# A change to a kernel

A Trainium2 kernel in raw Bass. Each change is traced through the code before it is run; then its result is given, and at the end why.

## The inputs

From the reference program:

~~~python
kernel_name = 'mk_flamingo_gated_d1_seqx_r4_d4fdd2'
~~~

The reference program's inputs, by name, type and shape:

~~~text
x: float32 [1, 2048, 256]
ctx_1024: float32 [1, 1601, 256]
g_xattn: float32 [1]
g_ffn: float32 [1]
L0_ffn_gate_w: float32 [256, 8]
L0_ffn_gate_b: float32 [8]
L0_ffn_expert_w: float32 [8, 256, 512]
L0_ffn_expert_b: float32 [8, 512]
L0_ffn_out_w: float32 [512, 256]
L0_ffn_out_b: float32 [256]
~~~

## The kernel

This version passes the check below. Parts that the changes do not touch are left out, as marked.

~~~python
from contextlib import ExitStack
import concourse.bass as bass
from concourse import mybir
ALU = mybir.AluOpType
ACT = mybir.ActivationFunctionType
F32 = mybir.dt.float32
F16 = mybir.dt.float16
I32 = mybir.dt.int32
AX_X = mybir.AxisListType.X
P = 128
BANK = 512
LN2 = 0.6931471805599453
PROB_SHIFT = 10 * LN2
CTX_SCALE = 2.0 ** 16
C_UNSCALE = 2.0 ** -16
W_SCALE = 2.0 ** 8
M_SCALE = 2.0 ** -8
OUT_UNSCALE = 2.0 ** -8
EPS = 1e-5
def bass_flamingo_gated_block(
    nc: bass.Bass,
    x: bass.AP,
# ... lines 23 to 33 left out
):
    _, T, D = x.shape
    S = ctx_rows.shape[1]
    NE, H, _ = expert_wt.shape
    O = out_w.shape[1]
    NT = T // P
    NS = -(-S // P)
    NF = S // P
    REST = S - NF * P
    SPARE = P - REST
    LEFT = REST - SPARE
    KD = D // P
    KH = H // P
    NC = T // BANK
    WS = 2
    NU = NE * KD
    WU = 4
    XG = 4
    NX = NT // XG
    POOL_T = T - BANK
    NSL = NT + NE - 1
    ROW = D + 3
    R_RS, R_NMR, R_ID = D, D + 1, D + 2
    ID_BITS = 3
    GROUP = 8
    WORDS = -(-NSL // GROUP)
    NOBODY = 1 << 20
    REGION = P + T
    EMPTY0 = NE * REGION
    assert 0 < LEFT and REST + LEFT <= P
    assert KD == 2 and NC == 4 and NS == NF + 1 and NF % 2 == 0 and D == O == 256 and NE == 1 << ID_BITS
    def below(i, n):
        return isinstance(i, int) and i < n
    with ExitStack() as stack:
        def sb(name, shape, dt):
            return stack.enter_context(nc.sbuf_tensor(name, shape, dt))
        def sem(name):
            return stack.enter_context(nc.semaphore(name))
# ... lines 72 to 77 left out
        wT = prob[:, :, :].rearrange("p b t -> p (b t)").bitcast(F16)[:, 0:WU * 2 * KH * P].rearrange(
            "p (u s c d) -> p u s c d", u=WU, s=2, c=KH)
        yT_hi = sb("yT_hi", [P, KD, T], F16)
        yT_lo = sb("yT_lo", [P, KD, T], F16)
        fold_hi, fold_lo = yT_hi, yT_lo
        cT_hi = sb("cT_hi", [P, NS, D], F16)
        cT_lo = sb("cT_lo", [P, NS, D], F16)
        ctxn_hi, ctxn_lo = cT_hi, cT_lo
        p_hi = sb("p_hi", [P, NS, T], F16)
        p_lo = sb("p_lo", [P, NS, T], F16)
        ow = p_lo[:, NF, :].bitcast(F32).rearrange("p (c o) -> p c o", c=KH)
        wT_late = [p[:, NF - KH:NF, :] for p in (p_hi, p_lo)]
        srt = p_lo[:, :, :].rearrange("p j t -> p (j t)")[:, 0:NSL * ROW * 2].bitcast(F32).rearrange("p (s w) -> p s w", w=ROW)
        srt_id = p_lo[:, :, :].rearrange("p j t -> p (j t)")[:, 0:NSL * ROW * 2].bitcast(I32).rearrange("p (s w) -> p s w", w=ROW)
        bias2 = p_hi[0:2, 0, 0:NE * O]
        assert NSL * ROW * 2 <= (NF - KH) * T and NU - WU <= NT and NU == NT
        stage = sb("stage", [P, KD * S], F32)
        ctxT = stage[:, :].rearrange("p (k s) -> p k s", k=KD)
        ew = stage[:, 0:WS * KH * D].rearrange("p (w c d) -> p w c d", w=WS, c=KH)
        late = ctx[:, :, :].rearrange("p j d -> p (j d)")
        y2 = late[:, 0:4 * D].rearrange("p (b d) -> p b d", b=4)
        y2T = late[:, 4 * D:8 * D].bitcast(F16).rearrange("p (b s k t) -> p b s k t", b=4, s=2, k=KD)
        bias_f = late[0:NE, 8 * D:9 * D]
        bias_hl = late[0:NE, 9 * D:10 * D].bitcast(F16).rearrange("e (s o) -> e s o", s=2)
        rest = 10 * D
        full = late[:, rest:rest + NE * NT].rearrange("p (e n) -> p e n", e=NE)
        before = late[:, rest + NE * NT:rest + NE * (NT + NE)].rearrange("p (e f) -> p e f", e=NE)
        rest += NE * (NT + NE)
        ended, begun, where = [late[:, rest + n * NSL * NE:rest + (n + 1) * NSL * NE].rearrange("p (s e) -> p s e", e=NE)
                               for n in range(3)]
        empty = sb("empty", [P, ROW], F32)
        empty_id = empty[:, :].bitcast(I32)[:, R_ID:R_ID + 1]
        ow_hi = sb("ow_hi", [P, KH, O], F16)
        ow_lo = sb("ow_lo", [P, KH, O], F16)
        eb = sb("eb", [P, KH, NE], F32)
        eb_hi = sb("eb_hi", [P, KH, NE], F16)
        eb_lo = sb("eb_lo", [P, KH, NE], F16)
        ob = sb("ob", [NE, O], F32)
        gw = sb("gw", [P, KD, NE], F32)
        gw_hi = sb("gw_hi", [P, KD, NE], F16)
        gw_lo = sb("gw_lo", [P, KD, NE], F16)
        gb = sb("gb", [P, NE], F32)
        gates = sb("gates", [P, 2], F32)
        tgates = sb("tgates", [P, 2], F32)
        gscale = sb("gscale", [P, 3], F32)
        ctxn_rest = sb("ctxn_rest", [P, D], F16)
        ctxn = sb("ctxn", [P, D], F32)
        ident = sb("ident", [P, P], F32)
        ones16 = sb("ones16", [P, P], F16)
        lower16 = sb("lower16", [P, P], F16)
        desc = sb("desc", [P, NE], F32)
        count_i = sb("count_i", [P, NSL], I32)
        first_i = sb("first_i", [P, NE], I32)
        where_i = sb("where_i", [P, NSL, NE], I32)
        first = sb("first", [P, NE], F32)
        where0 = sb("where0", [P, NSL, NE], F32)
        id_unit = sb("id_unit", [P, WORDS, GROUP], F32)
        slots = sb("slots", [P, NSL], F32)
        thr = sb("thr", [P, NT], F32)
        earlier = sb("earlier", [P, NE, NE], F32)
        eps = sb("eps", [P, 1], F32)
        spare = sb("spare", [P, 2], F32)
        held = sb("held", [P, 1], F32)
        stat6 = sb("stat6", [P, NT, 6], F32)
        stat2 = sb("stat2", [P, NT, 2], F32)
        sd = sb("sd", [P, NT], F32)
        rs = sb("rs", [P, NT], F32)
        newt = sb("newt", [P, NT], F32)
        nmr = sb("nmr", [P, NT], F32)
        cmax = sb("cmax", [P, NC], F32)
        smax = sb("smax", [P, NS], F32)
        nbias = sb("nbias", [P, NS], F32)
        zsum = sb("zsum", [P, NS], F32)
        rz = sb("rz", [P, NS], F32)
        bstat6 = sb("bstat6", [P, 2, 6], F32)
        bstat2 = sb("bstat2", [P, 2, 2], F32)
        bsd = sb("bsd", [P, 2], F32)
        lg = sb("lg", [P, NE], F32)
        lmax = sb("lmax", [P, 1], F32)
        wsel = sb("wsel", [P, NE], F32)
        wmax = sb("wmax", [P, 1], F32)
        onehot = sb("onehot", [P, NT, NE], F16)
        seen = sb("seen", [P, NT + 1, NE], F16)
        placing = sb("placing", [P, NE], F32)
        place = sb("place", [P, NT], I32)
        tiles = sb("tiles", [P, NE], F32)
        start = sb("start", [P, NE], F32)
        end = sb("end", [P, NE], F32)
        slot_f = sb("slot_f", [P, NSL], F32)
        slot_id = sb("slot_id", [P, WORDS, GROUP], F32)
        slot_ids = sb("slot_ids", [P, WORDS], I32)
        end_row = sb("end_row", [P, NE], F32)
        slot_row = sb("slot_row", [P, NSL], I32)
        ps = stack.enter_context(nc.psum_tensor("ps", [P, 8, BANK], F32))
        C_BANKS, FOLD_BANKS, T_BANKS, G_BANK, R_BANK, BIAS_BANK = (7, 5), (2, 3, 4, 7), (6, 0), 1, 0, 4
        logits_ps = ps[:, G_BANK, 0:NE]
        rank_ps = ps[:, R_BANK, 0:NE]
        count_ps = ps[:, G_BANK, NE:2 * NE]
        sorted_rows = nc.dram_tensor("sorted_rows", [NE * REGION + P, ROW], F32, kind="Internal").ap()
        def sems(text):
            return [sem(name) for name in text.split()]
        x_first = sem("x_first")
        x_loaded = [sem(f"x_loaded{g}") for g in range(NX)]
        ctxT_loaded = [sem(f"ctxT_loaded{g}") for g in range(3)]
        ew_loaded = [sem(f"ew_loaded{w}") for w in range(WS)]
        slot_loaded = [sem(f"slot_loaded{s}") for s in range(NSL)]
        ctx_loaded, small_loaded, ow_loaded, bias_loaded, bias_spread = sems(
            "ctx_loaded small_loaded ow_loaded bias_loaded bias_spread")
        sorted_out, padded, out_stored = sems("sorted_out padded out_stored")
        ident_zeroed, eps_ready, ident_ready, consts_ready, empty_ready, iota_done = sems(
            "ident_zeroed eps_ready ident_ready consts_ready empty_ready iota_done")
        stat6_done, stat2_done, sd_ready, rs_done, nmr_done, y_act, y_pool = sems(
            "stat6_done stat2_done sd_ready rs_done nmr_done y_act y_pool")
        tr_ready, tr_hi_done, tr_lo_done, cT_hi_done, cT_ready = sems(
            "tr_ready tr_hi_done tr_lo_done cT_hi_done cT_ready")
        tanh_done, gscale_ready, w_scaled, w_hi_done, w_ready = sems("tanh_done gscale_ready w_scaled w_hi_done w_ready")
        chunk_ready, cmax_done = sems("chunk_ready cmax_done")
        scores_ready, smax_done, nbias_ready, exp_done, p_hi_ready, p_lo_ready, p_lo_pool_ready = sems(
            "scores_ready smax_done nbias_ready exp_done p_hi_ready p_lo_ready p_lo_pool_ready")
        rz_ready, ctxn_done, ctxn_hi_done, ctxn_ready = sems("rz_ready ctxn_done ctxn_hi_done ctxn_ready")
        bias_acc, bias_step, rest_ready = sems("bias_acc bias_step rest_ready")
        wT_scaled, wT_hi_done, wT_lo_done, fold_ready, fold_hi_done, fold_lo_done = sems(
            "wT_scaled wT_hi_done wT_lo_done fold_ready fold_hi_done fold_lo_done")
        c_ready, x1_done, b6_done, b2_done, bsd_ready, brs_done, bnmr_ready = sems(
            "c_ready x1_done b6_done b2_done bsd_ready brs_done bnmr_ready")
        y2_ready, y2T_ready, y2T_hi_done, y2T_lo_done = sems("y2_ready y2T_ready y2T_hi_done y2T_lo_done")
        logits_ready, lg_done, lmax_done, wsel_done, wmax_done, onehot_ready, seen_ready = sems(
            "logits_ready lg_done lmax_done wsel_done wmax_done onehot_ready seen_ready")
        rank_ready, place_added, place_masked, place_ready = sems("rank_ready place_added place_masked place_ready")
        counts_ready, route_step, slot_ids_ready, slot_row_ready = sems(
            "counts_ready route_step slot_ids_ready slot_row_ready")
        z_act, z_dve, zT_ready, zT_hi_done, zT_lo_done, o_ready, o_done = sems(
            "z_act z_dve zT_ready zT_hi_done zT_lo_done o_ready o_done")
        x_view = x.rearrange("a (p i) d -> p (a i) d", i=NT)
        out_rows = out.rearrange("a t d -> (a t) d")
        ctx_full = ctx_rows[:, 0:NF * P, :].rearrange("a (j p) d -> p (a j) d", p=P)
        ctx_rest = ctx_rows[0, NF * P:S, :]
        ctxT_view = ctx_cols.rearrange("(k p) s -> p k s", p=P)
        CT_CUTS = (0, 2 * P, 8 * P, S)
        def group_io(n):
            src = ps[:, 6 + n % 2, :].rearrange("p (k c) -> p k c", k=KD)
            return src, [t[:, :, 2 * n * P:2 * (n + 1) * P] for t in (yT_hi, yT_lo)]
        NG = NT // 2
        def weights(n, part):
            return wT[:, n, part, :, :] if below(n, WU) else wT_late[part][:, :, bass.ds((n - WU) * P, P)]
        block = stack.enter_context(nc.Block())
        @block.sync
        def _(sp):
            sp.dma_start(xt[:, 0:2, :], x_view[:, 0:2, :]).then_inc(x_first, 16)
            sp.dma_start(xt[:, 2:XG, :], x_view[:, 2:XG, :]).then_inc(x_loaded[0], 16)
            for g in range(1, NX):
                sp.dma_start(xt[:, XG * g:XG * (g + 1), :], x_view[:, XG * g:XG * (g + 1), :]).then_inc(x_loaded[g], 16)
            for g in range(1, 3):
                a, b = CT_CUTS[g:g + 2]
                sp.dma_start(ctxT[:, :, a:b], ctxT_view[:, :, a:b]).then_inc(ctxT_loaded[g], 16)
            sp.dma_start(gates[:, 0:1], g_xattn.rearrange("(a b) -> a b", a=1).broadcast_to([P, 1])).then_inc(small_loaded, 16)
            sp.dma_start(gates[:, 1:2], g_ffn.rearrange("(a b) -> a b", a=1).broadcast_to([P, 1])).then_inc(small_loaded, 16)
            sp.dma_start(gw[:, :, :], gate_w.rearrange("(k p) e -> p k e", p=P)).then_inc(small_loaded, 16)
            sp.dma_start(gb[:, :], gate_b.rearrange("(a e) -> a e", a=1).broadcast_to([P, NE])).then_inc(small_loaded, 16)
            sp.dma_start(eb[:, :, :], expert_bt.rearrange("(c p) e -> p c e", p=P)).then_inc(small_loaded, 16)
            sp.dma_start(ow, out_w.rearrange("(c p) o -> p c o", p=P)).then_inc(ow_loaded, 16)
            sp.dma_start(ctx[:, 0:NF, :], ctx_full).then_inc(ctx_loaded, 16)
            sp.dma_start(ctx[0:REST, NF, :], ctx_rest).then_inc(ctx_loaded, 16)
            sp.dma_start(ob[:, :], out_b.rearrange("(a o) -> a o", a=1).broadcast_to([NE, O])).then_inc(bias_loaded, 16)
            sp.wait_ge(cT_ready, NS)
            def load_expert(e):
                sp.dma_start(ew[:, e % WS, :, :], expert_wt[e].rearrange("(c p) d -> p c d", p=P)).then_inc(ew_loaded[e % WS], 16)
            for e in range(WS):
                load_expert(e)
            sp.wait_ge(p_hi_ready, NS)
            sp.wait_ge(w_ready, KH)
            sp.dma_start(p_hi[REST:P, NF, :], p_hi[0:SPARE, NF, :]).then_inc(rest_ready, 16)
            sp.dma_start(p_lo[REST:REST + LEFT, NF, :], p_hi[SPARE:REST, NF, :]).then_inc(rest_ready, 16)
            sp.wait_ge(ctxn_ready, NS)
            sp.dma_start(ctxn_hi[REST:P, NF, :], ctxn_lo[0:SPARE, NF, :]).then_inc(rest_ready, 16)
            sp.dma_start(ctxn_rest[0:REST, :], ctxn_hi[0:REST, NF, :]).then_inc(rest_ready, 16)
            sp.dma_start(ctxn_rest[REST:REST + LEFT, :], ctxn_lo[SPARE:REST, NF, :]).then_inc(rest_ready, 16)
            for e in range(WS, NE):
                sp.wait_ge(wT_lo_done, KD * (e - WS + 1))
                load_expert(e)
            sp.wait_ge(empty_ready, 2)
            for e in range(NE + 1):
                sp.dma_start(sorted_rows[e * REGION:e * REGION + P, :], empty[:, :]).then_inc(padded, 16)
            sp.wait_ge(bias_step, 4)
            sp.wait_ge(c_ready, NT)
            for h in range(2):
                sp.dma_start(bias2[h:h + 1, :].rearrange("a (e o) -> a e o", e=NE),
                             bias_hl[:, h, :]).then_inc(bias_spread, 16)
            sp.wait_ge(slot_row_ready, 1)
            sp.wait_ge(sorted_out, 16 * NT)
            sp.wait_ge(padded, 16 * (NE + 1))
            for s in range(NSL):
                row = nc.sync.value_load(slot_row[0:1, s:s + 1], min_val=0, max_val=EMPTY0)
                sp.dma_start(srt[:, s, :], sorted_rows[bass.ds(row, P), :]).then_inc(slot_loaded[s], 16)
            sp.wait_ge(out_stored, 16 * NSL)
        @block.gpsimd
        def _(pool):
# ... lines 275 to 279 left out
            def split_columns(j, r):
                hi, lo = [t[:, j, :].rearrange("p (k c) -> p k c", k=KD)[:, :, 0:r] for t in (cT_hi, cT_lo)]
                src = ctxT[:, :, j * P:j * P + r]
                nc.gpsimd.tensor_copy(hi, src).then_inc(cT_hi_done, 1)
                pool.wait_ge(cT_hi_done, j + 1)
                nc.gpsimd.tensor_tensor(lo, src, hi, ALU.subtract).then_inc(cT_ready, 1)
            def norm_tiles(g):
                pool.wait_ge(nmr_done, g + 1)
                for i in range(XG * g + 2, XG * (g + 1)):
                    nc.gpsimd.tensor_scalar(ynorm[:, i, :], xt[:, i, :], rs[:, i:i + 1], nmr[:, i:i + 1],
                                            ALU.mult, ALU.add).then_inc(y_pool, 1)
# ... lines 291 to 303 left out
            def normalise_context(j, b, r):
                hi = ctxn_hi[0:r, bass.ds(j, 1), :].rearrange("p a d -> p (a d)")
                lo = ctxn_lo[0:r, bass.ds(j, 1), :].rearrange("p a d -> p (a d)")
                pool.wait_ge(ctxn_done, j + 1)
                nc.gpsimd.tensor_copy(hi, ctxn[0:r, :]).then_inc(ctxn_hi_done, 1)
                pool.wait_ge(ctxn_hi_done, j + 1)
                nc.gpsimd.tensor_tensor(lo, ctxn[0:r, :], hi, ALU.subtract).then_inc(ctxn_ready, 1)
                pool.wait_ge(p_hi_ready, j + 1)
                nc.gpsimd.tensor_tensor(p_lo[0:r, bass.ds(j, 1), POOL_T:T].rearrange("p a t -> p (a t)"), prob[0:r, b, POOL_T:T],
                                        p_hi[0:r, bass.ds(j, 1), POOL_T:T].rearrange("p a t -> p (a t)"),
                                        ALU.subtract).then_inc(p_lo_pool_ready, 1)
# ... lines 315 to 340 left out
            def split_weight(n, whole, hi, lo):
                nc.gpsimd.tensor_scalar(whole, whole, W_SCALE, None, ALU.mult).then_inc(w_scaled, 1)
                pool.wait_ge(w_scaled, n + 1)
                nc.gpsimd.tensor_copy(hi, whole).then_inc(w_hi_done, 1)
                pool.wait_ge(w_hi_done, n + 1)
                nc.gpsimd.tensor_tensor(lo, whole, hi, ALU.subtract).then_inc(w_ready, 1)
            def split_out_w(c):
                split_weight(c, ow[:, c, :], ow_hi[:, c, :], ow_lo[:, c, :])
# ... lines 349 to 373 left out
            def weight_low(n):
                unit = ew[:, n // KD % WS, :, n % KD * P:(n % KD + 1) * P]
                pool.wait_ge(wT_hi_done, n + 1)
                nc.gpsimd.tensor_scalar(unit, unit, W_SCALE, None, ALU.mult).then_inc(wT_scaled, 1)
                pool.wait_ge(wT_scaled, n + 1)
                nc.gpsimd.tensor_tensor(weights(n, 1), unit, weights(n, 0), ALU.subtract).then_inc(wT_lo_done, 1)
            def scatter(i):
                pool.wait_ge(place_ready, i + 1)
                pool.wait_ge(bnmr_ready, i + 1)
                nc.gpsimd.indirect_dma_start(sorted_rows, bass.IndirectOffsetOnAxis(ap=place[:, i:i + 1], axis=0),
                                             xr[:, i, :], None).then_inc(sorted_out, 16)
            for n in range(NU):
                weight_low(n)
                if n >= 3:
# ... lines 388 to 390 left out
            for s in range(NSL):
                pool.wait_ge(o_done, s + 1)
                nc.gpsimd.indirect_dma_start(out_rows, bass.IndirectOffsetOnAxis(ap=srt_id[:, s, R_ID:R_ID + 1], axis=0),
                                             srt[:, s, 0:D], None, bounds_check=T - 1, oob_is_err=False).then_inc(out_stored, 16)
        @block.scalar
        def _(act):
# ... lines 397 to 399 left out
            def root(g):
                act.wait_ge(stat2_done, XG * (g + 1))
                nc.scalar.activation(sd[:, XG * g:XG * (g + 1)], stat2[:, XG * g:XG * (g + 1), 1], ACT.Sqrt,
                                     bias=eps[:, 0:1]).then_inc(sd_ready, 1)
            def norm_tiles(g):
                act.wait_ge(nmr_done, g + 1)
                for i in range(XG * g, XG * g + 2):
                    nc.scalar.activation(ynorm[:, i, :], xt[:, i, :], ACT.Identity, bias=nmr[:, i:i + 1],
                                         scale=rs[:, i:i + 1]).then_inc(y_act, 1)
            def group_high(n):
                src, (hi, _) = group_io(n)
                act.wait_ge(tr_ready, n + 1)
                nc.scalar.activation(hi, src, ACT.Copy).then_inc(tr_hi_done, 1)
# ... lines 413 to 424 left out
            def softmax(j, b, r):
                act.wait_ge(nbias_ready, j + 1)
                if not below(j, 2):
                    act.wait_ge(p_lo_ready, j - 1)
                    act.wait_ge(p_lo_pool_ready, j - 1)
                nc.scalar.activation(prob[0:r, b, :], ps[0:r, 4 * b:4 * b + 4, :].rearrange("p a c -> p (a c)"), ACT.Exp,
                                     bias=nbias[0:r, bass.ds(j, 1)], accum_out=zsum[0:r, bass.ds(j, 1)]).then_inc(exp_done, 1)
                act.wait_ge(exp_done, j + 1)
                nc.scalar.activation(p_hi[0:r, bass.ds(j, 1), :].rearrange("p a t -> p (a t)"), prob[0:r, b, :],
                                     ACT.Copy).then_inc(p_hi_ready, 1)
# ... lines 435 to 442 left out
            def weight_high(n, slot, k, uses):
                act.wait_ge(ew_loaded[slot], 16 * uses)
                if not below(n, WU):
                    act.wait_ge(c_ready, n - WU + 1)
                nc.scalar.activation(weights(n, 0), ew[:, slot, :, k * P:(k + 1) * P], ACT.Copy,
                                     scale=W_SCALE).then_inc(wT_hi_done, 1)
            def fold_hi_copy(n):
                e, k = n // KD, n % KD
                act.wait_ge(fold_ready, n + 1)
                nc.scalar.activation(fold_hi[:, k, e * O:(e + 1) * O], ps[:, FOLD_BANKS[n % 4], 0:O], ACT.Copy,
                                     scale=gscale[:, 1:2]).then_inc(fold_hi_done, 1)
            def y2T_out(i, b):
                act.wait_ge(y2T_ready, i + 1)
                if not below(i, 2):
                    act.wait_ge(logits_ready, i - 1)
                nc.scalar.activation(y2T[:, b, 0, :, :], ps[:, T_BANKS[0], 0:D].rearrange("p (k t) -> p k t", k=KD),
                                     ACT.Copy).then_inc(y2T_hi_done, 1)
            def norm2(i, b):
                act.wait_ge(b2_done, i + 1)
                nc.scalar.activation(bsd[:, b:b + 1], bstat2[:, b, 1:2], ACT.Sqrt, bias=eps[:, 0:1]).then_inc(bsd_ready, 1)
                act.wait_ge(bnmr_ready, i + 1)
                if not below(i, 2):
                    act.wait_ge(y2T_ready, i - 1)
                row = xr[:, bass.ds(i, 1), :].rearrange("p a d -> p (a d)")
                nc.scalar.activation(y2[:, b, :], row[:, 0:D], ACT.Identity, bias=row[:, R_NMR:R_NMR + 1],
                                     scale=row[:, R_RS:R_RS + 1]).then_inc(y2_ready, 1)
            def slot_norm(s):
                act.wait_ge(slot_loaded[s], 16)
                if s >= 4:
                    act.wait_ge(zT_ready, s - 3)
                nc.scalar.activation(y2[:, s % 4, :], srt[:, s, 0:D], ACT.Identity, bias=srt[:, s, R_NMR:R_NMR + 1],
                                     scale=srt[:, s, R_RS:R_RS + 1]).then_inc(z_act, 1)
            def slot_hi(s):
                act.wait_ge(zT_ready, s + 1)
                if s >= 4:
                    act.wait_ge(o_ready, s - 3)
                nc.scalar.activation(y2T[:, s % 4, 0, :, :], ps[:, T_BANKS[s % 2], 0:D].rearrange("p (k t) -> p k t", k=KD),
                                     ACT.Copy).then_inc(zT_hi_done, 1)
            act.wait_ge(ctxn_done, NS)
            act.wait_ge(p_lo_ready, NS)
            act.wait_ge(p_lo_pool_ready, NS)
            def step(s, u):
                y2T_out(s - 1, 1 - u)
                norm2(s, u)
# ... lines 487 to 502 left out
            y2T_out(NT - 1, 1)
            for n in range(3, NU - 2):
                fold_hi_copy(n)
                if 11 <= n < 13:
                    slot_norm(2 * (n - 11))
            slot_hi(0)
            slot_hi(1)
            fold_hi_copy(NU - 2)
            fold_hi_copy(NU - 1)
            slot_norm(4)
            for s in range(2, NSL):
                slot_hi(s)
                if s % 2 == 0 and s + 4 < NSL:
                    slot_norm(s + 4)
        @block.vector
        def _(dve):
            def aggregate(g):
                dve.wait_ge(stat6_done, XG * (g + 1))
                for i in range(XG * g, XG * (g + 1)):
                    nc.vector.bn_aggr(stat2[:, i, :], stat6[:, i, :]).then_inc(stat2_done, 1)
# ... lines 523 to 525 left out
                def statistic(h):
                    if g + 1 < NX:
                        i = XG * (g + 1) + h
                        nc.vector.bn_stats(stat6[:, i, :], xt[:, i, :]).then_inc(stat6_done, 1)
# ... lines 530 to 551 left out
            def group_low(n):
                src, (hi, lo) = group_io(n)
                dve.wait_ge(tr_hi_done, n + 1)
                nc.vector.tensor_tensor(lo, src, hi, ALU.subtract).then_inc(tr_lo_done, 1)
# ... lines 556 to 566 left out
            def chunk_max(c):
                dve.wait_ge(chunk_ready, c + 1)
                nc.vector.tensor_reduce(cmax[:, c:c + 1], ps[:, c, :], AX_X, ALU.max).then_inc(cmax_done, 1)
            chunk_max(0)
            chunk_max(1)
# ... lines 572 to 582 left out
            def row_max(j, b, r):
                dve.wait_ge(scores_ready, j)
                c = bass.ds(j, 1)
                nc.vector.tensor_reduce(smax[0:r, c], ps[0:r, 4 * b:4 * b + 4, :].rearrange("p a c -> p (a c)"), AX_X,
                                        ALU.max).then_inc(smax_done, 1)
                dve.wait_ge(smax_done, j + 1)
                nc.vector.tensor_scalar(nbias[0:r, c], smax[0:r, c], -1.0, PROB_SHIFT, ALU.mult, ALU.add).then_inc(nbias_ready, 1)
            def split_prob(j, b, r):
                c = bass.ds(j, 1)
                dve.wait_ge(exp_done, j + 1)
                nc.vector.reciprocal(rz[0:r, c], zsum[0:r, c]).then_inc(rz_ready, 1)
                dve.wait_ge(rz_ready, j + 1)
                if not below(j, 1):
                    dve.wait_ge(ctxn_ready, j)
                nc.vector.tensor_scalar(ctxn[0:r, :], ctx[0:r, c, :].rearrange("p a d -> p (a d)"), rz[0:r, c],
                                        gscale[0:r, 0:1], ALU.mult, ALU.mult).then_inc(ctxn_done, 1)
                dve.wait_ge(p_hi_ready, j + 1)
                nc.vector.tensor_tensor(p_lo[0:r, c, 0:POOL_T].rearrange("p a t -> p (a t)"), prob[0:r, b, 0:POOL_T],
                                        p_hi[0:r, c, 0:POOL_T].rearrange("p a t -> p (a t)"), ALU.subtract).then_inc(p_lo_ready, 1)
# ... lines 602 to 614 left out
            def fold_lo_part(n):
                e, k = n // KD, n % KD
                dve.wait_ge(fold_hi_done, n + 1)
                w = slice(e * O, (e + 1) * O)
                nc.vector.scalar_tensor_tensor(out=fold_lo[:, k, w], in0=ps[:, FOLD_BANKS[n % 4], 0:O], scalar=gscale[:, 1:2],
                                               in1=fold_hi[:, k, w], op0=ALU.mult, op1=ALU.subtract).then_inc(fold_lo_done, 1)
            def folded_bias():
                dve.wait_ge(ctxn_done, NS)
                dve.wait_ge(bias_acc, 1)
                dve.wait_ge(bias_loaded, 16)
                nc.vector.scalar_tensor_tensor(out=bias_f, in0=ps[0:NE, BIAS_BANK, 0:O], scalar=C_UNSCALE, in1=ob[:, :],
                                               op0=ALU.mult, op1=ALU.add).then_inc(bias_step, 1)
                dve.wait_ge(bias_step, 1)
                nc.vector.tensor_scalar(bias_f, bias_f, gscale[0:NE, 2:3], None, ALU.mult).then_inc(bias_step, 1)
                dve.wait_ge(bias_step, 2)
                nc.vector.tensor_copy(bias_hl[:, 0, :], bias_f).then_inc(bias_step, 1)
                dve.wait_ge(bias_step, 3)
                nc.vector.tensor_tensor(bias_hl[:, 1, :], bias_f, bias_hl[:, 0, :], ALU.subtract).then_inc(bias_step, 1)
            def choose(i):
                last = not below(i, 1)
                dve.wait_ge(logits_ready, i + 1)
                nc.vector.tensor_tensor(lg[:, :], logits_ps, gb[:, :], ALU.add).then_inc(lg_done, 1)
                if last:
                    place_add(i - 1)
                dve.wait_ge(lg_done, i + 1)
                nc.vector.tensor_reduce(lmax[:, :], lg[:, :], AX_X, ALU.max).then_inc(lmax_done, 1)
                if last:
                    place_mask(i - 1)
                dve.wait_ge(lmax_done, i + 1)
                nc.vector.scalar_tensor_tensor(out=wsel[:, :], in0=lg[:, :], scalar=lmax[:, 0:1], in1=desc[:, :],
                                               op0=ALU.is_equal, op1=ALU.mult).then_inc(wsel_done, 1)
                if last:
                    place_sum(i - 1)
                dve.wait_ge(wsel_done, i + 1)
                nc.vector.tensor_reduce(wmax[:, :], wsel[:, :], AX_X, ALU.max).then_inc(wmax_done, 1)
                dve.wait_ge(wmax_done, i + 1)
                nc.vector.tensor_scalar(onehot[:, bass.ds(i, 1), :].rearrange("p a e -> p (a e)"), wsel[:, :], wmax[:, 0:1],
                                        None, ALU.is_equal).then_inc(onehot_ready, 1)
                dve.wait_ge(onehot_ready, i + 1)
                nc.vector.tensor_tensor(seen[:, bass.ds(i + 1, 1), :], seen[:, bass.ds(i, 1), :], onehot[:, bass.ds(i, 1), :],
                                        ALU.add).then_inc(seen_ready, 1)
            def place_add(i):
                dve.wait_ge(rank_ready, i + 1)
                nc.vector.tensor_tensor(placing[:, :], rank_ps, first[:, :], ALU.add).then_inc(place_added, 1)
            def place_mask(i):
                dve.wait_ge(place_added, i + 1)
                nc.vector.tensor_tensor(placing[:, :], placing[:, :], onehot[:, bass.ds(i, 1), :].rearrange("p a e -> p (a e)"),
                                        ALU.mult).then_inc(place_masked, 1)
            def place_sum(i):
                dve.wait_ge(place_masked, i + 1)
                with nc.allow_low_precision(reason="small whole numbers"):
                    nc.vector.tensor_reduce(place[:, bass.ds(i, 1)], placing[:, :], AX_X, ALU.add).then_inc(place_ready, 1)
            def residual(i, b):
                row = xr[:, bass.ds(i, 1), :].rearrange("p a d -> p (a d)")
                dve.wait_ge(c_ready, i + 1)
                nc.vector.scalar_tensor_tensor(out=row[:, 0:D], in0=ps[:, C_BANKS[b], 0:D], scalar=C_UNSCALE, in1=row[:, 0:D],
                                               op0=ALU.mult, op1=ALU.add).then_inc(x1_done, 1)
                dve.wait_ge(x1_done, i + 1)
                nc.vector.memset(held[:, :], 0.0)
                nc.vector.bn_stats(bstat6[:, b, :], row[:, 0:D]).then_inc(b6_done, 1)
                dve.wait_ge(b6_done, i + 1)
                nc.vector.memset(held[:, :], 0.0)
                nc.vector.bn_aggr(bstat2[:, b, :], bstat6[:, b, :]).then_inc(b2_done, 1)
            def residual_scale(i, b):
                row = xr[:, bass.ds(i, 1), :].rearrange("p a d -> p (a d)")
                dve.wait_ge(bsd_ready, i + 1)
                nc.vector.reciprocal(row[:, R_RS:R_RS + 1], bsd[:, b:b + 1]).then_inc(brs_done, 1)
                dve.wait_ge(brs_done, i + 1)
                nc.vector.scalar_tensor_tensor(out=row[:, R_NMR:R_NMR + 1], in0=bstat2[:, b, 0:1], scalar=-1.0,
                                               in1=row[:, R_RS:R_RS + 1], op0=ALU.mult, op1=ALU.mult).then_inc(bnmr_ready, 1)
            def y2T_low(i, b):
                dve.wait_ge(y2T_hi_done, i + 1)
                nc.vector.tensor_tensor(y2T[:, b, 1, :, :], ps[:, T_BANKS[0], 0:D].rearrange("p (k t) -> p k t", k=KD),
                                        y2T[:, b, 0, :, :], ALU.subtract).then_inc(y2T_lo_done, 1)
            def route():
                step = [0]
                def done(ins):
                    step[0] += 1
                    ins.then_inc(route_step, 1)
                def wait():
                    dve.wait_ge(route_step, step[0])
                dve.wait_ge(counts_ready, 1)
                done(nc.vector.tensor_tensor(full, count_ps.unsqueeze(2).broadcast_to([P, NE, NT]),
                                             thr[:, :].unsqueeze(1).broadcast_to([P, NE, NT]), ALU.is_gt))
                place_add(NT - 1)
                wait()
                done(nc.vector.tensor_reduce(tiles[:, :], full, AX_X, ALU.add))
                place_mask(NT - 1)
                wait()
                done(nc.vector.tensor_tensor(before, tiles[:, :].unsqueeze(1).broadcast_to([P, NE, NE]), earlier[:, :, :], ALU.mult))
                place_sum(NT - 1)
                wait()
                done(nc.vector.tensor_reduce(start[:, :], before, AX_X, ALU.add))
                wait()
                done(nc.vector.tensor_tensor(end[:, :], start[:, :], tiles[:, :], ALU.add))
                done(nc.vector.scalar_tensor_tensor(out=end_row[:, :], in0=start[:, :], scalar=float(P), in1=count_ps,
                                                    op0=ALU.mult, op1=ALU.add))
                fold_lo_part(5)
                wait()
                per_slot = slots[:, :].unsqueeze(2).broadcast_to([P, NSL, NE])
                done(nc.vector.tensor_tensor(ended, end[:, :].unsqueeze(1).broadcast_to([P, NSL, NE]), per_slot, ALU.is_le))
                done(nc.vector.tensor_tensor(begun, start[:, :].unsqueeze(1).broadcast_to([P, NSL, NE]), per_slot, ALU.is_le))
                done(nc.vector.tensor_tensor(where, end_row[:, :].unsqueeze(1).broadcast_to([P, NSL, NE]), where0[:, :, :], ALU.add))
                wait()
                done(nc.vector.tensor_tensor(begun, begun, ended, ALU.subtract))
                fold_lo_part(6)
                wait()
                done(nc.vector.tensor_tensor(where, where, begun, ALU.mult))
                wait()
                done(nc.vector.tensor_reduce(slot_f[:, :], where, AX_X, ALU.add))
                fold_lo_part(7)
                wait()
                nc.vector.tensor_scalar(slot_row[:, :], slot_f[:, :], float(EMPTY0), None, ALU.add).then_inc(slot_row_ready, 1)
                fold_lo_part(8)
                dve.wait_ge(slot_row_ready, 1)
                done(nc.vector.tensor_reduce(slot_f[:, :], ended, AX_X, ALU.add))
                wait()
                flat = slot_id[:, :, :].rearrange("p g n -> p (g n)")[:, 0:NSL]
                units = id_unit[:, :, :].rearrange("p g n -> p (g n)")[:, 0:NSL]
                done(nc.vector.scalar_tensor_tensor(out=flat, in0=slot_f[:, :], scalar=float(NE - 1), in1=units,
                                                    op0=ALU.min, op1=ALU.mult))
                fold_lo_part(9)
                wait()
                with nc.allow_low_precision(reason="whole numbers of 24 bits"):
                    nc.vector.tensor_reduce(slot_ids[:, :], slot_id[:, :, :], AX_X, ALU.add).then_inc(slot_ids_ready, 1)
                fold_lo_part(10)
            def slot_norm(s):
                dve.wait_ge(slot_loaded[s], 16)
                if s >= 4:
                    dve.wait_ge(zT_ready, s - 3)
                nc.vector.tensor_scalar(y2[:, s % 4, :], srt[:, s, 0:D], srt[:, s, R_RS:R_RS + 1], srt[:, s, R_NMR:R_NMR + 1],
                                        ALU.mult, ALU.add).then_inc(z_dve, 1)
            def slot_lo(s):
                dve.wait_ge(zT_hi_done, s + 1)
                nc.vector.tensor_tensor(y2T[:, s % 4, 1, :, :], ps[:, T_BANKS[s % 2], 0:D].rearrange("p (k t) -> p k t", k=KD),
                                        y2T[:, s % 4, 0, :, :], ALU.subtract).then_inc(zT_lo_done, 1)
            def slot_sum(s):
                dve.wait_ge(o_ready, s + 1)
                if s % 2 == 0:
                    dve.wait_ge(z_act, s // 2 + 1)
                nc.vector.scalar_tensor_tensor(out=srt[:, s, 0:D], in0=ps[:, C_BANKS[s % 2], 0:O], scalar=OUT_UNSCALE,
                                               in1=srt[:, s, 0:D], op0=ALU.mult, op1=ALU.add).then_inc(o_done, 1)
            def step(s, u):
                choose(s - 2)
                y2T_low(s - 1, 1 - u)
                residual(s, u)
                residual_scale(s, u)
            folded_bias()
            residual(0, 0)
            residual_scale(0, 0)
            residual(1, 1)
            residual_scale(1, 1)
            y2T_low(0, 0)
            dve.wait_ge(consts_ready, 8 + NE + GROUP + 1)
            dve.wait_ge(w_ready, KH + 3)
            residual(2, 0)
            residual_scale(2, 0)
            y2T_low(1, 1)
            choose(0)
            step(3, 1)
            with dve.Fori(2, NT // 2) as h:
                step(2 * h, 0)
                step(2 * h + 1, 1)
            choose(NT - 2)
            for n in range(3):
                fold_lo_part(n)
            y2T_low(NT - 1, 1)
            choose(NT - 1)
            fold_lo_part(3)
            fold_lo_part(4)
            route()
            for n in range(11, NU - 2):
                fold_lo_part(n)
                if n < 13:
                    slot_norm(2 * (n - 11) + 1)
            slot_lo(0)
            slot_lo(1)
            fold_lo_part(NU - 2)
            fold_lo_part(NU - 1)
            slot_norm(5)
            slot_lo(2)
            slot_lo(3)
            slot_norm(7)
            for s in range(4, NSL):
                slot_sum(s - 4)
                slot_lo(s)
                if s % 2 == 1 and s + 4 < NSL:
                    slot_norm(s + 4)
            for s in range(NSL - 4, NSL):
                slot_sum(s)
        @block.tensor
        def _(pe):
            def transposes(n):
                bank = ps[:, 6 + n % 2, :]
                if n >= 2:
                    pe.wait_ge(tr_hi_done, n - 1)
                    pe.wait_ge(tr_lo_done, n - 1)
                g = n // 2
                if n % 2 == 0:
                    pe.wait_ge(y_act, 2 * g + 2)
                else:
                    pe.wait_ge(y_pool, 2 * g + 2)
                for k in range(KD):
                    for h in range(2):
                        ins = nc.tensor.transpose(bank[:, (2 * k + h) * P:(2 * k + h + 1) * P],
                                                  ynorm[:, 2 * n + h, k * P:(k + 1) * P], ident[:, :])
                ins.then_inc(tr_ready, 1)
            def score_products(j, b, r, chunks):
                for k in range(KD):
                    for part, others in ((cT_hi, (yT_hi, yT_lo)), (cT_lo, (yT_hi,))):
                        w = part[:, bass.ds(j, 1), :].rearrange("p a d -> p (a d)")[:, k * P:k * P + r]
                        for other in others:
                            for c in chunks:
                                first = k == 0 and part is cT_hi and other is yT_hi
                                last = k == KD - 1 and part is cT_lo
                                ins = nc.tensor.matmul(ps[0:r, 4 * b + c, :], w, other[:, k, c * BANK:(c + 1) * BANK],
                                                       start=first, stop=last)
                return ins
            def scores(j, b, r):
                pe.wait_ge(cT_ready, j + 1)
                pe.wait_ge(exp_done, j - 1)
                score_products(j, b, r, range(NC)).then_inc(scores_ready, 1)
            def first_scores(j, c):
                pe.wait_ge(tr_hi_done, NG if j == 1 and c >= 2 else 2 * c + 2)
                pe.wait_ge(tr_lo_done, NG if j == 1 and c >= 2 else 2 * c + 2)
                pe.wait_ge(cT_ready, j + 1)
                ins = score_products(j, j, P, [c])
                if j == 0:
                    ins.then_inc(chunk_ready, 1)
                elif c == NC - 1:
                    ins.then_inc(scores_ready, 1)
            def keep_warm(n):
                with pe.Fori(0, n // KH):
                    for c in range(KH):
                        nc.tensor.transpose(ps[:, 5, c * P:(c + 1) * P], ident[:, :], ident[:, :])
            pe.wait_ge(ident_ready, 1)
            pe.wait_ge(x_first, 16)
# ... lines 852 to 873 left out
            def fold_products(n):
                pe.wait_ge(wT_lo_done, n + 1)
                if n >= 4:
                    pe.wait_ge(fold_lo_done, n - 3)
                m = 0
                for c in range(KH):
                    for part, other in ((0, ow_hi), (0, ow_lo), (1, ow_hi)):
                        ins = nc.tensor.matmul(ps[:, FOLD_BANKS[n % 4], 0:O], weights(n, part)[:, c, :], other[:, c, :],
                                               start=m == 0, stop=m == 3 * KH - 1)
                        m += 1
                ins.then_inc(fold_ready, 1)
            def bias_products():
                m = 0
                for c in range(KH):
                    for part, other in ((eb_hi, ow_hi), (eb_hi, ow_lo), (eb_lo, ow_hi)):
                        ins = nc.tensor.matmul(ps[0:NE, BIAS_BANK, 0:O], part[:, c, :], other[:, c, :],
                                               start=m == 0, stop=m == 3 * KH - 1)
                        m += 1
                ins.then_inc(bias_acc, 1)
            def attend(i, b, tiles):
                if 0 in tiles and not below(i, 2):
                    pe.wait_ge(x1_done, i - 1)
                for j in tiles:
                    r = P if j < NF else REST
                    products = [(p_hi, ctxn_hi[0:r, j, :]), (p_hi, ctxn_lo[0:r, j, :]), (p_lo, ctxn_hi[0:r, j, :])]
                    if j == NF and not below(i, 2):
                        products = [(p_hi, ctxn_hi[:, j, :]), (p_lo, ctxn_rest[0:REST + LEFT, :])]
                    for m, (left, right) in enumerate(products):
                        ins = nc.tensor.matmul(ps[:, C_BANKS[b], 0:D], left[0:right.shape[0], j, bass.ds(i * P, P)], right,
                                               start=j == 0 and m == 0, stop=j == NS - 1 and m == len(products) - 1)
                if NS - 1 in tiles:
                    ins.then_inc(c_ready, 1)
            def y2_transposes(i, b):
                pe.wait_ge(y2_ready, i + 1)
                if not below(i, 1):
                    pe.wait_ge(y2T_lo_done, i)
                for k in range(KD):
                    ins = nc.tensor.transpose(ps[:, T_BANKS[0], k * P:(k + 1) * P], y2[:, b, k * P:(k + 1) * P], ident[:, :])
                ins.then_inc(y2T_ready, 1)
            def logits(i, b):
                pe.wait_ge(y2T_lo_done, i + 1)
                if not below(i, 1):
                    pe.wait_ge(lg_done, i)
                m = 0
                for k in range(KD):
                    for part, other in ((0, gw_hi), (0, gw_lo), (1, gw_hi)):
                        ins = nc.tensor.matmul(logits_ps, y2T[:, b, part, k, :], other[:, k, :], start=m == 0, stop=m == 3 * KD - 1)
                        m += 1
                ins.then_inc(logits_ready, 1)
            def ranks(i):
                pe.wait_ge(seen_ready, i + 1)
                if not below(i, 1):
                    pe.wait_ge(place_added, i)
                nc.tensor.matmul(rank_ps, lower16[:, :], onehot[:, bass.ds(i, 1), :].rearrange("p a e -> p (a e)"),
                                 start=True, stop=False)
                nc.tensor.matmul(rank_ps, ones16[:, :], seen[:, bass.ds(i, 1), :].rearrange("p a e -> p (a e)"),
                                 start=False, stop=True).then_inc(rank_ready, 1)
            def counts():
                pe.wait_ge(seen_ready, NT)
                nc.tensor.matmul(count_ps, ones16[:, :], seen[:, NT, :], start=True, stop=True).then_inc(counts_ready, 1)
            EARLY = NF - 1
            pe.wait_ge(exp_done, NF)
            pe.wait_ge(w_ready, KH + 3)
            bias_products()
            pe.wait_ge(p_lo_ready, EARLY)
            pe.wait_ge(p_lo_pool_ready, EARLY)
            pe.wait_ge(ctxn_ready, EARLY)
            attend(0, 0, range(EARLY))
            attend(1, 1, range(EARLY))
            pe.wait_ge(p_lo_ready, NS)
            pe.wait_ge(p_lo_pool_ready, NS)
            pe.wait_ge(ctxn_ready, NS)
            attend(0, 0, range(EARLY, NS))
            attend(1, 1, range(EARLY, NS))
            def step(s, u):
                attend(s, u, range(4))
                ranks(s - 3)
                logits(s - 2, u)
                attend(s, u, range(4, 10))
                y2_transposes(s - 1, 1 - u)
                attend(s, u, range(10, NS))
            attend(2, 0, range(7))
            y2_transposes(0, 0)
            pe.wait_ge(rest_ready, 80)
            attend(2, 0, range(7, NS))
            logits(0, 0)
            y2_transposes(1, 1)
            attend(3, 1, range(5))
            logits(1, 1)
            attend(3, 1, range(5, 8))
            ranks(0)
            attend(3, 1, range(8, 10))
            y2_transposes(2, 0)
            attend(3, 1, range(10, NS))
            with pe.Fori(1, NT // 4) as h:
                for m in range(4):
                    step(4 * h + m, m % 2)
            fold_products(0)
            ranks(NT - 3)
            logits(NT - 2, 0)
            fold_products(1)
            pe.wait_ge(bias_step, 1)
            fold_products(2)
            y2_transposes(NT - 1, 1)
            ranks(NT - 2)
            pe.wait_ge(x1_done, NT - 1)
            fold_products(3)
            logits(NT - 1, 1)
            fold_products(4)
            fold_products(5)
            ranks(NT - 1)
            counts()
            for n in range(6, NU - 2):
                fold_products(n)
            def slot_transposes(s):
                pe.wait_ge(z_dve if s % 2 else z_act, s // 2 + 1)
                if s >= 2:
                    pe.wait_ge(zT_lo_done, s - 1)
                for k in range(KD):
                    ins = nc.tensor.transpose(ps[:, T_BANKS[s % 2], k * P:(k + 1) * P], y2[:, s % 4, k * P:(k + 1) * P], ident[:, :])
                ins.then_inc(zT_ready, 1)
            def slot_products(s):
                off = ((ids[s // GROUP] >> (ID_BITS * (s % GROUP))) & (NE - 1)) * O
                if s >= 2:
                    pe.wait_ge(o_done, s - 1)
                dst = ps[:, C_BANKS[s % 2], 0:O]
                nc.tensor.matmul(dst, ones16[0:2, :], bias2[:, bass.ds(off, O)], start=True, stop=False)
                pe.wait_ge(zT_lo_done, s + 1)
                m = 0
                for k in range(KD):
                    for part, other in ((0, fold_hi), (0, fold_lo), (1, fold_hi)):
                        ins = nc.tensor.matmul(dst, y2T[:, s % 4, part, k, :], other[:, k, bass.ds(off, O)],
                                               start=False, stop=m == 3 * KD - 1)
                        m += 1
                ins.then_inc(o_ready, 1)
            pe.wait_ge(slot_ids_ready, 1)
            ids = [nc.tensor.value_load(slot_ids[0:1, g:g + 1], min_val=0, max_val=(1 << ID_BITS * GROUP) - 1)
                   for g in range(WORDS)]
            slot_transposes(0)
            slot_transposes(1)
            fold_products(NU - 2)
            fold_products(NU - 1)
            slot_transposes(2)
            slot_transposes(3)
            pe.wait_ge(fold_hi_done, NU)
            pe.wait_ge(fold_lo_done, NU)
            pe.wait_ge(bias_spread, 32)
            for s in range(4, NSL):
                slot_products(s - 4)
                slot_transposes(s)
            for s in range(NSL - 4, NSL):
                slot_products(s)
_INS = [('x', None), ('ctx_1024', None), ('ctx_1024', (2, 1, 0)), ('g_xattn', None), ('g_ffn', None), ('L0_ffn_gate_w', None),
        ('L0_ffn_gate_b', None), ('L0_ffn_expert_w', (0, 2, 1)), ('L0_ffn_expert_b', (1, 0)), ('L0_ffn_out_w', None),
        ('L0_ffn_out_b', None)]
_OUTS = [((1, 2048, 256), 'float32')]
def kernel(**inputs):
    import numpy as _np
    import concourse.bacc as _bacc
    from concourse import mybir as _mybir
    from concourse.bass_utils import run_bass_kernel_spmd as _run
    nc = _bacc.Bacc("TRN2", target_bir_lowering=False, num_devices=1)
    arrays, args = {}, []
    for name, order in _INS:
        a = _np.asarray(inputs[name])
        if order is not None:
            a = a.transpose(order)
            name = name + "_t"
        a = _np.ascontiguousarray(a)
        if name == "ctx_1024_t":
            a = a.reshape(a.shape[0:2])
        arrays[f"in_{name}_dram"] = a
        args.append(nc.dram_tensor(f"in_{name}_dram", a.shape, _mybir.dt.from_np(a.dtype), kind="ExternalInput").ap())
    for i, (shape, dtype) in enumerate(_OUTS):
        dt = _mybir.dt.from_np(_np.dtype(dtype))
        args.append(nc.dram_tensor(f"out_{i}_dram", shape, dt, kind="ExternalOutput").ap())
    bass_flamingo_gated_block(nc, *args)
    r = _run(nc, [arrays], core_ids=[0])
    got = tuple(r.results[0][f"out_{i}_dram"] for i in range(len(_OUTS)))
    return got[0]
~~~

## The check

Each version is built for the chip and then run in the instruction-level simulator with its race detector on. The run must end, and the outputs must be finite and agree with the reference within bounds. A version can fail by a data race, a semaphore race, a deadlock, NaN or inf, wrong values, a read of memory that it has not written, or a refusal by the build. The simulator fills memory that was never written with NaN and refuses most reads of bytes that still belong to an earlier tile. The race detector takes semaphore waits and drains, with what follows from them, as order. Queue order serves between TensorE's matmuls and transposes, except in the row-tile case below; on another engine it does not order a compute instruction's write after an earlier compute instruction's read, whatever the distance. It also counts as data races, when nothing orders them, two engines on one PSUM bank and 32-partition quadrant, reads included; two matmuls from different row tiles of one tiling mode into one bank and quadrant; and two Pool instructions in which different Q7 cores both read or both write the same 16 partitions, the cores being counted from each operand's start partition. A wait on an engine's compute instruction covers its earlier compute instructions. Most reads of SBUF or PSUM bytes last written under another tensor's name are refused, padding included.

## Change 1, to the kernel above

~~~diff
--- before.py
+++ after.py
@@ -1001,6 +1001,8 @@
                 pe.wait_ge(zT_lo_done, s + 1)
                 m = 0
                 for k in range(KD):
+                    if s == 0 and k == KD - 1:
+                        pe.wait_ge(fold_lo_done, NU)
                     for part, other in ((0, fold_hi), (0, fold_lo), (1, fold_hi)):
                         ins = nc.tensor.matmul(dst, y2T[:, s % 4, part, k, :], other[:, k, bass.ds(off, O)],
                                                start=False, stop=m == 3 * KD - 1)
@@ -1015,8 +1017,7 @@
             fold_products(NU - 1)
             slot_transposes(2)
             slot_transposes(3)
-            pe.wait_ge(fold_hi_done, NU)
-            pe.wait_ge(fold_lo_done, NU)
+            pe.wait_ge(fold_lo_done, NU - 1)
             pe.wait_ge(bias_spread, 32)
             for s in range(4, NSL):
                 slot_products(s - 4)
~~~

### Trace

1. Hunk 1, in `slot_products`: adds `pe.wait_ge(fold_lo_done, NU)` when `s == 0 and k == KD - 1`, ahead of the three k = 1 matmuls. Hunk 2, before the slot loop: drops `pe.wait_ge(fold_hi_done, NU)` and weakens `pe.wait_ge(fold_lo_done, NU)` to `NU - 1`. Touched: semaphores `fold_hi_done`, `fold_lo_done`; reads of `fold_hi`, `fold_lo` (aliases of `yT_hi`, `yT_lo`, `[P, 2, T]`).

2. Constants: KD = 2, NE = 8, so NU = 16 and NT = 16; O = 256, NSL = 23. Fold unit n has `e, k = n // KD, n % KD`. It writes `fold_hi[:, k, e*O:(e+1)*O]` on ScalarE and the same slice of `fold_lo` on VectorE. Unit 15 is e = 7, k = 1; unit 14 is e = 7, k = 0. All k = 0 units are even, the last being 14.

3. What does `fold_lo_done >= 15` imply? Increments come only from `fold_lo_part(n)`, one each, on VectorE. The calls run n = 0..2, 3, 4, then 5..10 inside `route`, 11..13, then 14, 15. Order is strictly ascending on one engine. ScalarE/VectorE queues are strict FIFO, as the Trainium skill's PSUM page says, so the 15th increment is unit 14's and covers units 0..14. Value 15 therefore means every k = 0 slice of `fold_lo` has been written.

4. Does it also cover `fold_hi`? `fold_lo_part(n)` begins with `dve.wait_ge(fold_hi_done, n + 1)`. Unit 14's low part waits for `fold_hi_done >= 15`, and the high copies run in ascending order: n = 3..13 in the printed loop, then 14 and 15; units 0..2 lie in left-out lines, but the per-unit counts require them earlier. Hence `fold_lo_done >= 15` follows `fold_hi` units 0..14, and 16 follows all sixteen. The dropped wait is implied transitively, and the race detector takes what follows from waits as order.

5. First trip, `slot_products(0)`, called at s = 4 of the loop. The bias matmul reads `ones16` and `bias2`, guarded by `bias_spread` 32, which is kept. Then `zT_lo_done >= 1`. At k = 0, three matmuls read `other[:, 0, bass.ds(off, O)]` with a runtime `off` between 0 and 7*256. Could off = 1792 reach into k = 1? The range is 1792..2047 inside T = 2048, so it stays in row k = 0. Those columns belong to even units, done at 15.

6. Is the read with a runtime offset taken by the detector as the whole k row? Even then it spans only `[:, 0, 0:2048]`, while unit 15 writes bytes `[:, 1, 1792:2048]`. These are disjoint.

7. At k = 1, `pe.wait_ge(fold_lo_done, NU)` comes first, then the reads of row 1. Middle trip s = 10 has no such wait, but it is later on the tensor queue, behind the one at s = 0; a wait at the sequencer precedes all later issue. The last trip s = 22 is the same. `s` is a Python integer, so the condition is resolved at build.

8. Can the new wait deadlock? Before it TensorE has issued `fold_products(14)` and `(15)`, `slot_transposes(0..3)`. VectorE reaches `fold_lo_part(15)` after `slot_lo(0)`, `slot_lo(1)`, which need `zT_hi_done` 1, 2 from `slot_hi(0)`, `slot_hi(1)`, fed by `slot_transposes(0)`, `(1)`. ScalarE then does `fold_hi_copy(14)`, `(15)`. None waits on `o_ready`. `slot_transposes(3)` needs `zT_lo_done >= 2`, also earlier in VectorE. `slot_lo(2)` follows unit 15, and nothing before the new wait needs it. So 16 arrives.

9. Does starting matmuls early collide on a PSUM bank? `slot_products(0)` writes bank `C_BANKS[0]` = 7. FOLD_BANKS = (2, 3, 4, 7): unit 15 uses `FOLD_BANKS[15 % 4]` = `FOLD_BANKS[3]` = 7. ScalarE's `fold_hi_copy(15)` and VectorE's `fold_lo_part(15)` read bank 7, columns 0:256, all partitions.

10. What orders those reads before the bias matmul? Formerly `fold_lo_done >= 16`. Now only `>= 15`, `bias_spread`, and for s = 0 `zT_lo_done >= 1`. `slot_lo(0)` precedes `fold_lo_part(14)` on VectorE, so none of these covers unit 15. The `o_done` wait starts at s = 2. The matmul with `start=True` into bank 7 may run while unit 15 is being copied out, or before, overwriting the fold product.

11. Does `slot_transposes(2)`/`(3)` close it? They wait on `zT_lo_done` 1 and 2 and on `z_act`/`z_dve` 2. `z_act` 2 is `slot_norm(2)`, and `z_dve` 2 is `slot_norm(3)`, both before unit 14. Nothing there covers unit 15.

12. The operand side is sound, but bank 7 is shared and its only release was the weakened wait. TensorE's bias matmul of slot 0 is unordered against both engines' reads of unit 15: a data race on PSUM, with corrupted fold values as a possible consequence. The detector should report the race first.

Verdict before the run: it fails with a data race (chance of passing: 4 in 100).

### Result

The version failed with a data race.

~~~text
PsumBankConflict: PSUM bank conflict (core 0): Activation READ(ps) and the earlier PE WRITE(ps) both use PSUM bank 7, partitions 0-31, and nothing orders them: the earlier instruction is PE instruction #1384 and engine Activation is only synchronized with PE instructions through #1379.
Prior Instruction I-3579 :  PE Matmult out=[dt.float32@ps_set+3584:[[4096, 128], [1, 256]]] in=[dt.float16@p_hi_set:R[PE_tmp_3577][[26624, 2], [1, 256]], dt.float16@ones16_set:[[128, 2], [1, 128]]] start_tensor_calc=True stop_tensor_calc=False tile_size=(32, 128) tile_position=(0, 0) 
Current Instruction I-1278 : ACT Activation wait:S[fold_ready]>=16 out=[dt.float16@yT_hi_set+3840:[[4096, 128], [1, 256]]] in=[dt.float32@ps_set+3584:[[4096, 128], [1, 256]], 0, dt.float32@gscale_set+1:[[3, 128], [1, 1]], 0] func=ActivationFunctionType.Copy  update:S[fold_hi_done]++1
~~~

## Trying a fix

Step 10 found this fault: PE Matmult I-3579, slot 0's bias product, and Activation I-1278, unit 15's high copy at `fold_ready` >= 16, share bank 7 unordered. Slot 0 needs an already released bank. Swapping slot parity gives it bank 5 and preserves the early start.

~~~diff
--- before.py
+++ after.py
@@ -753,5 +753,5 @@
                 if s % 2 == 0:
                     dve.wait_ge(z_act, s // 2 + 1)
-                nc.vector.scalar_tensor_tensor(out=srt[:, s, 0:D], in0=ps[:, C_BANKS[s % 2], 0:O], scalar=OUT_UNSCALE,
+                nc.vector.scalar_tensor_tensor(out=srt[:, s, 0:D], in0=ps[:, C_BANKS[1 - s % 2], 0:O], scalar=OUT_UNSCALE,
                                                in1=srt[:, s, 0:D], op0=ALU.mult, op1=ALU.add).then_inc(o_done, 1)
             def step(s, u):
@@ -997,5 +997,5 @@
                 if s >= 2:
                     pe.wait_ge(o_done, s - 1)
-                dst = ps[:, C_BANKS[s % 2], 0:O]
+                dst = ps[:, C_BANKS[1 - s % 2], 0:O]
                 nc.tensor.matmul(dst, ones16[0:2, :], bias2[:, bass.ds(off, O)], start=True, stop=False)
                 pe.wait_ge(zT_lo_done, s + 1)
~~~

Bank 5 was last read by `residual(15, 1)`, which precedes `fold_lo_part(14)` on VectorE, so `fold_lo_done` >= 15 covers it. Slot 1 enters bank 7 behind slot 0's wait for 16, which covers both copies of unit 15. From slot 2 on, `o_done` still releases the bank used two slots earlier. Producer and reader are swapped together. The remaining risk is a left-out use of bank 5, which seems small. Chance of passing: 93 in 100.

The patched version passed the check.

The run confirms that the changed bank order passes with `fold_lo_done` at `NU - 1`; it was not run on a chip. The patch cures the fault: slot 0 no longer touches unit 15's bank, and no wait was added. It gives up nothing of the change. The two edits were tested only together, and together they keep each slot's products and `slot_sum` on one bank. No other printed place needs mending.

## Why change 1 failed

Two engines on one PSUM bank and quadrant need an order, reads included; the check states this rule, as does the PSUM page of the Trainium skill. Before the change, the waits for all `NU` units ahead of the slot loop released the bank as well as the operands. `fold_lo_part(15)` on VectorE was left equally unordered. A chip would be exposed to `PSUM_COLLISION` and wrong fold values; this was not run.

The trace in hindsight. The verdict was right. Steps 9 and 10 decided it. Step 11 tests the transposes too and holds: `zT_lo_done` 2 and the second `z_act` and `z_dve` each come from an instruction that precedes unit 15's copy on its own engine, and none of them follows a wait for the other engine's copy.

Two slips leave the verdict unchanged. Step 10 counts slot 0's `zT_lo_done` >= 1 among the waits ahead of the bias matmul, but `slot_products` issues that matmul before the wait; of the slot calls, `slot_transposes(2)` and `(3)` are the ones that wait on `zT_lo_done` ahead of it. Step 12 calls the weakened wait the only release of bank 7, but the dropped `fold_hi_done` wait had also covered the ScalarE read.

Steps 3 to 7 on the operands stand, and the patched version's pass agrees with them: it kept the weakened `fold_lo_done` wait and left the `fold_hi_done` wait out. Step 4 infers units 0 to 2 of the high copies from lines left out. The failing run settles the ScalarE conflict; it does not name the VectorE one, though the same code leaves it open.

To carry over. When a wait is weakened because its operand data is needed later, check also which PSUM banks that wait was releasing: the next access to such a bank, a matmul with or without `start=True` included, must be ordered against every other engine's reads and writes of the same bank and quadrant.
